# A change to a kernel

A Trainium2 kernel in raw Bass for eight cores. Each change is traced through the code before it is run; then its result is given, and at the end why.

## The inputs

From the reference program:

~~~python
kernel_name = 'mk_dlrm_tower_d1_rec_r8_9e8cac'
~~~

The reference program's inputs, by name, type and shape, before any split over the cores:

~~~text
dense_ctx: float32 [2048, 16]
ids: int32 [2048, 40]
tbl_0: float32 [12500, 32]
tbl_1: float32 [125000, 32]
tbl_2: float32 [12500, 32]
tbl_3: float32 [1250, 32]
tbl_4: float32 [125000, 32]
tbl_5: float32 [1250, 32]
tbl_6: float32 [1000, 32]
tbl_7: float32 [1250, 32]
tbl_8: float32 [1000, 32]
tbl_9: float32 [1250, 32]
tbl_10: float32 [1000, 32]
tbl_11: float32 [1000, 32]
tbl_12: float32 [1000, 32]
tbl_13: float32 [125000, 32]
tbl_14: float32 [125000, 32]
tbl_15: float32 [1000, 32]
tbl_16: float32 [12500, 32]
tbl_17: float32 [12500, 32]
tbl_18: float32 [1250, 32]
tbl_19: float32 [1000, 32]
tbl_20: float32 [12500, 32]
tbl_21: float32 [1000, 32]
tbl_22: float32 [1000, 32]
tbl_23: float32 [1000, 32]
tbl_24: float32 [125000, 32]
tbl_25: float32 [1000, 32]
tbl_26: float32 [12500, 32]
tbl_27: float32 [12500, 32]
tbl_28: float32 [125000, 32]
tbl_29: float32 [12500, 32]
tbl_30: float32 [12500, 32]
tbl_31: float32 [1000, 32]
tbl_32: float32 [1250, 32]
tbl_33: float32 [1000, 32]
tbl_34: float32 [12500, 32]
tbl_35: float32 [12500, 32]
tbl_36: float32 [1000, 32]
tbl_37: float32 [1000, 32]
tbl_38: float32 [12500, 32]
tbl_39: float32 [1000, 32]
W_top1: float32 [32, 512]
b_top1: float32 [512]
W_top2: float32 [512, 256]
b_top2: float32 [256]
W_top3: float32 [256, 1]
L0_rec_W: float32 [780, 32, 32]
L0_rec_dense_w: float32 [780, 16]
L0_rec_dense_b: float32 [16]
L0_rec_gamma: float32 [16]
L0_rec_beta: float32 [16]
~~~

## The kernel

This version passes the check below.

~~~python
from contextlib import ExitStack
import concourse.bass as bass
from concourse import mybir
F32 = mybir.dt.float32
F32R = mybir.dt.float32r
I32 = mybir.dt.int32
U16 = mybir.dt.uint16
ALU = mybir.AluOpType
ACT = mybir.ActivationFunctionType
CORES = 8
P = 128
BATCH = 2048
NB = BATCH // CORES
BT = NB // P
FIELDS = 40
E = 32
D = 16
LN_EPS = 0.001
HID1, HID2 = 512, 256
M1, M2 = HID1 // P, HID2 // P
CF = P // E
CHUNKS = FIELDS // CF
ALONE_WITH = {0: None, 2: None, 4: 2, 6: None, 8: 6}
BATCHES = [((0, 0),)]
for _J in range(1, CHUNKS):
    _slots = [(I, _J) for I in range(_J + 1)]
    if _J % 2 == 0:
        _slots.pop()
        if ALONE_WITH[_J] is not None:
            _slots += [(ALONE_WITH[_J], ALONE_WITH[_J]), (_J, _J)]
    BATCHES += [tuple(_slots[n:n + 2]) for n in range(0, len(_slots), 2)]
OPS = [[(r, I, J) for r in rs for I, J in slots if CF * I + r < CF * J + CF - 1] for slots in BATCHES for rs in ((0, 1), (2, 3))]
NO, N_BATCH = len(OPS), len(BATCHES)
FIRST_BATCH = [min(b for b in range(N_BATCH) if BATCHES[b][-1][1] == J) for J in range(CHUNKS)]
UNIT0 = [sum(len(us) for us in OPS[:o]) for o in range(NO)]
NU = sum(len(us) for us in OPS)
W_BLOCK0 = [J * (J + 1) // 2 for J in range(CHUNKS + 1)]
T_RING, PROD_RING, RED_LAG = 3, 6, 2
def tile_of(o, n):
    return (n + len(OPS[o - 1]) * (o % 2)) % CF
TILE_UNITS = [[UNIT0[o] + n for o in range(NO) for n in range(len(OPS[o])) if tile_of(o, n) == tile]
              for tile in range(CF)]
HOT_FIELDS = [6, 8, 10, 11, 12, 15, 19, 21, 22, 23, 25, 31, 33, 36, 37, 39, 3, 5, 7, 9]
GATHER_FIELDS = [f for f in range(FIELDS) if f not in HOT_FIELDS]
HOT_CHUNKS = (0, 1, 2, 4, 6)
GATHER_CHUNKS = (3, 5, 7, 8, 9)
HOT_K = {0: 8, 1: 8, 2: 8, 4: 8, 6: 10}
ONES = [(J, k) for J in HOT_CHUNKS for k in range(HOT_K[J])]
ONES_RING = 14
DVE_BEFORE = {
    (0, 0): 0, (0, 1): 0, (0, 2): 0, (0, 3): 0, (0, 4): 0, (0, 5): 0,
    (1, 0): 0, (1, 1): 0, (1, 2): 0, (1, 3): 0, (1, 4): 0, (1, 5): 0, (1, 6): 0,
    (2, 0): 2, (2, 1): 2, (2, 2): 2, (2, 3): 2, (2, 4): 2, (2, 5): 2,
    (4, 0): 4, (4, 2): 6, (4, 4): 7,
    (6, 0): 15, (6, 4): 17, (6, 8): 19,
}
ACT_ONES = [q for q, block in enumerate(ONES) if block not in DVE_BEFORE]
ROW_BLOCKS = max(HOT_K.values())
_FIELDS_OF = {J: (HOT_FIELDS[CF * HOT_CHUNKS.index(J):] if J in HOT_CHUNKS else GATHER_FIELDS[CF * GATHER_CHUNKS.index(J):])[:CF]
              for J in range(CHUNKS)}
ORDER = [f for J in range(CHUNKS) for f in _FIELDS_OF[J]]
TBL0 = {J: sum(CF * HOT_K[i] for i in HOT_CHUNKS if i < J) for J in HOT_CHUNKS}
TBL_BLOCKS = sum(CF * HOT_K[i] for i in HOT_CHUNKS)
W_CHUNKS = [0, 3, 5, 7, 8, CHUNKS]
W_PARTS = [(W_BLOCK0[a], W_BLOCK0[b]) for a, b in zip(W_CHUNKS, W_CHUNKS[1:])]
DW_CHUNKS = [0, 4, 6, 8, CHUNKS]
DW_PARTS = [(UNIT0[2 * FIRST_BATCH[a]], UNIT0[2 * FIRST_BATCH[b]] if b < CHUNKS else NU)
            for a, b in zip(DW_CHUNKS, DW_CHUNKS[1:])]
LOADS = [
    ('ids', 0), ('table', 0), ('ids', 1), ('w', 0), ('table', 1), ('ids', 2), ('table', 2), ('dw', 0), ('ident', 0),
    ('ids', 4), ('w', 1), ('gathered', 3), ('table', 4), ('ids', 6), ('dw', 1), ('w', 2),
    ('gathered', 5), ('table', 6), ('dw', 2), ('w', 3), ('gathered', 7), ('w', 4), ('dw', 3), ('const', 0),
]
ACT_COPIES = {2: 0, 4: 1}
ACT_LAST_COPIES = tuple(range(7, CHUNKS))
ACT_COLS = tuple(ACT_COPIES.values()) + ACT_LAST_COPIES
DVE_COLS = tuple(J for J in range(CHUNKS) if J not in ACT_COLS)
FIRST_SHARED = 13
SHARED = [2 * b + 1 for b in range(FIRST_SHARED, N_BATCH) if OPS[2 * b + 1][-1][0] == CF - 1]
GATHERS_LEFT = 8
COPY_RING = 3
PIECES = {b: [] for b in range(-1, N_BATCH)}
PIECES[-1] = [('pick', ONES.index((0, k))) for k in range(HOT_K[0])]
for _J in range(1, CHUNKS):
    _first, _count = FIRST_BATCH[_J - 1], FIRST_BATCH[_J] - FIRST_BATCH[_J - 1]
    if _J in GATHER_CHUNKS:
        PIECES[FIRST_BATCH[_J] - 1].append(('rows', _J))
    else:
        for _k in range(HOT_K[_J]):
            PIECES[_first + _k * _count // HOT_K[_J]].append(('pick', ONES.index((_J, _k))))
WARM_START, WARM_STATS, WARM_NORM = 22, 4, 3
def dlrm_tower(nc, dram, y_out):
    with ExitStack() as stack:
        def sb(name, shape, dt=F32):
            return stack.enter_context(nc.sbuf_tensor(name, shape, dt))
        def psum(name, shape):
            return stack.enter_context(nc.psum_tensor(name, shape, F32))
        def sem(name):
            return stack.enter_context(nc.semaphore(name))
        t_ps = psum("t_ps", [P, T_RING, 2, 2, NB])
        h_ps = psum("h_ps", [P, 512])
        plain_ps = psum("plain_ps", [P, 2, NB])
        w = sb("w", [P, W_BLOCK0[CHUNKS], P])
        dw = sb("dw", [P, NU * D])
        n_idx = len(GATHER_FIELDS) * BT
        idx = sb("idx", [P, n_idx + 2 * ROW_BLOCKS], I32)
        row_no = idx[:, n_idx:].bitcast(F32).rearrange("p (s k) -> p s k", s=2)
        x_rows = sb("x_rows", [P, len(GATHER_CHUNKS), BT, P])
        hot_ids = sb("hot_ids", [P, len(HOT_CHUNKS), CF * NB], U16)
        hot_tbl = sb("hot_tbl", [P, TBL_BLOCKS, E])
        hot_ones = sb("hot_ones", [P, ONES_RING, CF, NB])
        t_copy = sb("t_copy", [P, COPY_RING, 2, NB])
        one = sb("one", [P, 1])
        x_cols = sb("x_cols", [P, CHUNKS, NB])
        prod = sb("prod", [P, PROD_RING, CF, NB])
        ident = sb("ident", [P, P])
        warm = sb("warm", [P, NB], F32R)
        h_sb = sb("h_sb", [P, NB])
        sel_sb = sb("sel_sb", [P, D])
        sel_t = sb("sel_t", [D, P])
        centre = sb("centre", [D, P])
        sel_c = sb("sel_c", [P, P])
        stats = sb("stats", [P, BT, 6])
        mv = sb("mv", [P, BT, 2])
        eps = sb("eps", [P, 1])
        std = sb("std", [P, BT])
        inv = sb("inv", [P, BT])
        no_use, no_use2 = sb("no_use", [P, 1]), sb("no_use2", [P, 1])
        gamma_sb = sb("gamma_sb", [P, 1])
        cat_t = sb("cat_t", [P, NB])
        y_sb = sb("y_sb", [1, NB])
        b1_sb = sb("b1_sb", [P, M1])
        spare = hot_ones[:].rearrange("p q c b -> p (q c b)")
        a1 = spare[:, 0:M1 * NB].rearrange("p (m b) -> p m b", m=M1)
        a2 = spare[:, M1 * NB:(M1 + M2) * NB].rearrange("p (m b) -> p m b", m=M2)
        scaled, normed = [spare[:, (M1 + M2 + n) * NB:(M1 + M2 + n + 1) * NB] for n in (0, 1)]
        w2_sb = spare[:, 2048:2048 + M1 * HID2].rearrange("p (m h) -> p m h", m=M1)
        w1_sb = spare[:, 3072:3072 + P]
        b2_sb = sb("b2_sb", [P, M2])
        w3_sb = sb("w3_sb", [P, M2])
        s_ids = sem("s_ids")
        s_ident_in = sem("s_ident_in")
        s_dw = [sem(f"s_dw{n}") for n in range(len(DW_PARTS))]
        s_const = sem("s_const")
        s_hot_ids = {J: sem(f"s_hot_ids{J}") for J in HOT_CHUNKS}
        s_hot_tbl = {J: sem(f"s_hot_tbl{J}") for J in HOT_CHUNKS}
        s_ones_dve = sem("s_ones_dve")
        s_ones_act = sem("s_ones_act")
        s_far = sem("s_far")
        s_one = sem("s_one")
        s_sent = sem("s_sent")
        s_picked = sem("s_picked")
        s_w = [sem(f"s_w{n}") for n in range(len(W_PARTS))]
        s_x = {J: sem(f"s_x{J}") for J in GATHER_CHUNKS}
        s_warm = sem("s_warm")
        s_plain = sem("s_plain")
        s_cols_act = sem("s_cols_act")
        s_cols_dve = sem("s_cols_dve")
        s_t = sem("s_t")
        s_prod = sem("s_prod")
        s_t_copy = sem("s_t_copy")
        s_prod_pool = sem("s_prod_pool")
        s_red = sem("s_red")
        s_ones = sem("s_ones")
        s_h = sem("s_h")
        s_z = sem("s_z")
        s_eps = sem("s_eps")
        s_stats = sem("s_stats")
        s_var = sem("s_var")
        s_inv = sem("s_inv")
        s_centre = sem("s_centre")
        s_sel_c = sem("s_sel_c")
        s_centred = sem("s_centred")
        s_scaled = sem("s_scaled")
        s_inv_cols = sem("s_inv_cols")
        s_normed = sem("s_normed")
        s_std = sem("s_std")
        s_h1 = sem("s_h1")
        s_a1_act = sem("s_a1_act")
        s_a1_dve = sem("s_a1_dve")
        s_h2 = sem("s_h2")
        s_a2_act = sem("s_a2_act")
        s_a2_dve = sem("s_a2_dve")
        s_yps = sem("s_yps")
        s_y = sem("s_y")
        s_out = sem("s_out")
        CONSTS = [(sel_sb[:], "sel"), (sel_t[:], "sel_t"), (centre[:], "centre"), (gamma_sb[:], "gamma"),
                  (cat_t[:], "ctx_in"), (w1_sb, "w1"), (b1_sb[:], "b1"), (w2_sb, "w2"),
                  (b2_sb[:], "b2"), (w3_sb[:], "w3")]
        N_CONST = len(CONSTS)
        GATHERED = 16 * BT * CF
        def slots_of(o):
            n = len(OPS[o])
            if len(BATCHES[o // 2]) == 1:
                return t_ps[:, o % T_RING, 0:n, 0, :]
            return t_ps[:, o % T_RING].rearrange("p n s b -> p (n s) b")[:, 0:n, :]
        def shared_units(o):
            return sum(r == CF - 1 for r, _, _ in OPS[o]) if o in SHARED else 0
        t_banks = t_ps[:].rearrange("p o n s b -> p (o n) (s b)")
        z_ps = plain_ps[:, 0, 0:BT * D].rearrange("p (t d) -> p t d", d=D)
        sel_c_ps = plain_ps[:, 1, 0:P]
        centred_ps = t_banks[:, 0, 0:NB]
        inv_ps = t_banks[:, 1, 0:NB]
        h1_ps = [t_banks[:, 2 + m, 0:NB] for m in range(M1)]
        h2_ps = [[t_banks[:, 0, 0:P], t_banks[:, 1, 0:P]], [h_ps[:, 0:P], plain_ps[:, 0, 0:P]]]
        y_ps = [t_banks[0:1, 2, 0:P], t_banks[0:1, 3, 0:P]]
        def wait_cols(engine, n):
            if n - 1 in ACT_COLS:
                engine.wait_ge(s_cols_act, ACT_COLS.index(n - 1) + 1)
            else:
                engine.wait_ge(s_cols_dve, DVE_COLS.index(n - 1) + 1)
        block = stack.enter_context(nc.Block())
        def load(step, n):
            if step == 'ids':
                h = HOT_CHUNKS.index(n)
                nc.sync.dma_start(hot_ids[:, h, :], dram["hot_ids"][h]).then_inc(s_hot_ids[n], 16)
            elif step == 'gathered':
                nc.sync.wait_ge(s_x[n], GATHERED)
            elif step == 'ident':
                nc.sync.dma_start(ident[:, :], dram["ident"]).then_inc(s_ident_in, 16)
            elif step == 'table':
                b0, b1 = TBL0[n], TBL0[n] + CF * HOT_K[n]
                nc.sync.dma_start(hot_tbl[:, b0:b1, :].rearrange("p b e -> p (b e)"),
                                  dram["hot_tables"][:, b0 * E:b1 * E]).then_inc(s_hot_tbl[n], 16)
            elif step == 'w':
                g0, g1 = W_PARTS[n]
                nc.sync.dma_start(w[:, g0:g1, :].rearrange("p g c -> p (g c)"), dram["w"][:, g0 * P:g1 * P]).then_inc(s_w[n], 16)
            else:
                cols = slice(DW_PARTS[n][0] * D, DW_PARTS[n][1] * D)
                nc.sync.dma_start(dw[:, cols], dram["dw"][:, cols]).then_inc(s_dw[n], 16)
        @block.sync
        def _(sp):
            for step, n in LOADS:
                if step != 'const':
                    load(step, n)
                    continue
                sp.wait_ge(s_picked, len(ONES))
                for dst, src in CONSTS:
                    sp.dma_start(dst, dram[src]).then_inc(s_const, 16)
            sp.wait_ge(s_y, BT)
            sp.dma_start(y_out, y_sb[:, :]).then_inc(s_out, 16)
            sp.wait_ge(s_out, 16)
        @block.gpsimd
        def _(pool):
            def gather(at):
                n, t, c = at // (BT * CF), at // CF % BT, at % CF
                J = GATHER_CHUNKS[n]
                if at:
                    pool.wait_ge(s_sent, at)
                pool.indirect_dma_start(
                    x_rows[:, n, t, E * c:E * c + E], None, dram[f"tbl_{ORDER[CF * J + c]}"],
                    bass.IndirectOffsetOnAxis(ap=idx[:, at:at + 1], axis=0), engine_sem=s_sent,
                ).then_inc(s_x[J], 16)
            pool.wait_ge(s_ids, 16)
            for at in range(n_idx - GATHERS_LEFT):
                gather(at)
            for made, o in enumerate(SHARED):
                if made < GATHERS_LEFT:
                    gather(n_idx - GATHERS_LEFT + made)
                n, own, J = shared_units(o), len(OPS[o]) - shared_units(o), OPS[o][-1][2]
                if made == 0 or OPS[SHARED[made - 1]][-1][2] != J:
                    wait_cols(pool, J + 1)
                pool.wait_ge(s_t_copy, made + 1)
                pool.wait_ge(s_red, o + 1 - PROD_RING)
                xj = x_cols[:, J, :].rearrange("p (u b) -> p u b", u=1).to_broadcast([P, n, NB])
                nc.gpsimd.tensor_tensor(prod[:, o % PROD_RING, own:own + n, :], t_copy[:, made % COPY_RING, 0:n, :], xj,
                                        ALU.mult).then_inc(s_prod_pool, 1)
        @block.scalar
        def _(act):
            def copy_y(t):
                act.wait_ge(s_yps, t + 1)
                nc.scalar.activation(y_sb[:, t * P:t * P + P], y_ps[t], ACT.Copy).then_inc(s_y, 1)
            nc.scalar.dma_start(idx[:, :], dram["ids_in"]).then_inc(s_ids, 16)
            act.wait_ge(s_one, 1)
            nc.scalar.activation(no_use[:, :], one[:, :], ACT.Abs)
            act.wait_ge(s_ids, 16)
            for made, q in enumerate(ACT_ONES):
                J, k = ONES[q]
                if made in ACT_COPIES:
                    chunk = ACT_COPIES[made]
                    act.wait_ge(s_picked, ONES.index((chunk, HOT_K[chunk] - 1)) + 1)
                    nc.scalar.activation(x_cols[:, chunk, :], plain_ps[:, 0, :], ACT.Copy).then_inc(s_cols_act, 1)
                if made == 0 or ONES[ACT_ONES[made - 1]][0] != J:
                    act.wait_ge(s_hot_ids[J], 16)
                if q >= ONES_RING:
                    act.wait_ge(s_picked, q + 1 - ONES_RING)
                block = hot_ones[:, q % ONES_RING].rearrange("p c b -> p (c b)")
                nc.scalar.activation(block, hot_ids[:, HOT_CHUNKS.index(J), :], ACT.Abs,
                                     bias=row_no[:, 1, k:k + 1]).then_inc(s_far, 1)
                act.wait_ge(s_far, made + 1)
                nc.scalar.activation(block, block, ACT.Relu, bias=one[:, 0:1], scale=-1.0).then_inc(s_ones_act, 1)
            for J in range(BATCHES[FIRST_SHARED][-1][1], CHUNKS):
                for b in range(FIRST_BATCH[J], FIRST_BATCH[J + 1] if J + 1 < CHUNKS else N_BATCH):
                    if b == FIRST_BATCH[J] and J in ACT_LAST_COPIES:
                        act.wait_ge(s_plain, GATHER_CHUNKS.index(J) + 1)
                        nc.scalar.activation(x_cols[:, J, :], plain_ps[:, 0, :], ACT.Copy).then_inc(s_cols_act, 1)
                    o = 2 * b + 1
                    if o in SHARED:
                        n, copied = shared_units(o), SHARED.index(o)
                        act.wait_ge(s_t, o + 1)
                        if copied >= COPY_RING:
                            act.wait_ge(s_prod_pool, copied + 1 - COPY_RING)
                        nc.scalar.activation(t_copy[:, copied % COPY_RING, 0:n, :], t_ps[:, o % T_RING, 1, 0:n, :],
                                             ACT.Copy).then_inc(s_t_copy, 1)
                    if b == FIRST_BATCH[CHUNKS - 1] - 1:
                        act.wait_ge(s_eps, 1)
                        nc.scalar.activation(no_use2[:, :], eps[:, :], ACT.Sqrt)
            act.wait_ge(s_const, 16 * N_CONST)
            act.wait_ge(s_centre, 1)
            nc.scalar.activation(sel_c[:, :], sel_c_ps, ACT.Copy).then_inc(s_sel_c, 1)
            act.wait_ge(s_red, NO)
            nc.scalar.activation(h_sb[:, :], h_ps[:, 0:NB], ACT.Copy).then_inc(s_h, 1)
            act.wait_ge(s_var, 1)
            nc.scalar.activation(std[:, :], mv[:, :, 1], ACT.Sqrt, bias=eps[:, :]).then_inc(s_std, 1)
            for m in range(0, M1, 2):
                act.wait_ge(s_h1, m + 1)
                nc.scalar.activation(a1[:, m, :], h1_ps[m], ACT.Relu, bias=b1_sb[:, m:m + 1]).then_inc(s_a1_act, 1)
            for t in range(BT):
                act.wait_ge(s_h2, M2 * t + 1)
                nc.scalar.activation(a2[:, 0, t * P:t * P + P], h2_ps[t][0], ACT.Relu,
                                     bias=b2_sb[:, 0:1]).then_inc(s_a2_act, 1)
                if t:
                    copy_y(t - 1)
            copy_y(BT - 1)
        @block.vector
        def _(dve):
            nc.vector.memset(one[:, :], 1.0).then_inc(s_one, 1)
            nc.vector.memset(warm[:, :].bitcast(F32), 1.0).then_inc(s_warm, 1)
            nc.vector.memset(h_ps[:, 0:NB], 1.0).then_inc(s_ones, 1)
            nc.vector.memset(eps[:, :], LN_EPS).then_inc(s_eps, 1)
            def ones(q):
                J, k = ONES[q]
                if k == 0:
                    dve.wait_ge(s_hot_ids[J], 16)
                if q >= ONES_RING:
                    dve.wait_ge(s_picked, q + 1 - ONES_RING)
                nc.vector.tensor_scalar(hot_ones[:, q % ONES_RING].rearrange("p c b -> p (c b)"),
                                        hot_ids[:, HOT_CHUNKS.index(J), :], row_no[:, 0, k:k + 1], None,
                                        ALU.is_equal).then_inc(s_ones_dve, 1)
            dve.wait_ge(s_ids, 16)
            for o, units in enumerate(OPS):
                n, J = len(units) - shared_units(o), units[-1][2]
                for block, before in DVE_BEFORE.items():
                    if before == o:
                        ones(ONES.index(block))
                if o == 2 * FIRST_BATCH[J]:
                    if J in DVE_COLS:
                        if J in GATHER_CHUNKS:
                            dve.wait_ge(s_plain, GATHER_CHUNKS.index(J) + 1)
                        else:
                            dve.wait_ge(s_picked, ONES.index((J, HOT_K[J] - 1)) + 1)
                        nc.vector.tensor_copy(x_cols[:, J, :], plain_ps[:, 0, :]).then_inc(s_cols_dve, 1)
                    wait_cols(dve, J + 1)
                dve.wait_ge(s_t, o + 1)
                if o >= PROD_RING:
                    dve.wait_ge(s_red, o + 1 - PROD_RING)
                if units[0][2] == J:
                    xj = x_cols[:, J, :].rearrange("p (u b) -> p u b", u=1).to_broadcast([P, n, NB])
                    nc.vector.tensor_tensor(prod[:, o % PROD_RING, 0:n, :], slots_of(o)[:, 0:n, :], xj, ALU.mult).then_inc(s_prod, 1)
                    continue
                other = units[0][2]
                for u in range(0, n, 2):
                    last = nc.vector.tensor_tensor(prod[:, o % PROD_RING, u:u + 2, :], slots_of(o)[:, u:u + 2, :],
                                                   x_cols[:, other:J + 1:J - other, :], ALU.mult)
                last.then_inc(s_prod, 1)
            dve.wait_ge(s_z, 1)
            for t in range(BT):
                last = nc.vector.bn_stats(stats[:, t, :], z_ps[:, t, :])
            last.then_inc(s_stats, 1)
            dve.wait_ge(s_stats, 1)
            for t in range(BT):
                last = nc.vector.bn_aggr(mv[:, t, :], stats[:, t, :])
            last.then_inc(s_var, 1)
            dve.wait_ge(s_const, 16 * N_CONST)
            dve.wait_ge(s_centred, 1)
            nc.vector.tensor_scalar(scaled, centred_ps, gamma_sb[:, 0:1], None, ALU.mult).then_inc(s_scaled, 1)
            dve.wait_ge(s_std, 1)
            nc.vector.reciprocal(inv[:, :], std[:, :]).then_inc(s_inv, 1)
            dve.wait_ge(s_scaled, 1)
            dve.wait_ge(s_inv_cols, 1)
            nc.vector.tensor_tensor(normed, inv_ps, scaled, ALU.mult).then_inc(s_normed, 1)
            for m in range(1, M1, 2):
                dve.wait_ge(s_h1, m + 1)
                nc.vector.tensor_scalar(a1[:, m, :], h1_ps[m], b1_sb[:, m:m + 1], 0.0, ALU.add, ALU.max).then_inc(s_a1_dve, 1)
            for t in range(BT):
                dve.wait_ge(s_h2, M2 * t + 2)
                nc.vector.tensor_scalar(a2[:, 1, t * P:t * P + P], h2_ps[t][1], b2_sb[:, 1:2], 0.0, ALU.add,
                                        ALU.max).then_inc(s_a2_dve, 1)
        @block.tensor
        def _(pe):
            def keep_up(n, spare):
                for _ in range(n):
                    nc.tensor.matmul(spare, warm[:, 0:P], warm[:, :], start=True, stop=True)
            def pick(q):
                J, k = ONES[q]
                if k == 0:
                    pe.wait_ge(s_hot_tbl[J], 16)
                    if J:
                        wait_cols(pe, J)
                if (J, k) in DVE_BEFORE:
                    pe.wait_ge(s_ones_dve, sum(block in DVE_BEFORE for block in ONES[:q + 1]))
                else:
                    pe.wait_ge(s_ones_act, ACT_ONES.index(q) + 1)
                for c in range(CF):
                    last = nc.tensor.matmul(plain_ps[E * c:E * c + E, 0, :], hot_tbl[:, TBL0[J] + c * HOT_K[J] + k, :],
                                            hot_ones[:, q % ONES_RING, c, :], start=(k == 0), stop=(k == HOT_K[J] - 1),
                                            tile_position=(0, E * c))
                last.then_inc(s_picked, 1)
            def rows(J):
                if J == GATHER_CHUNKS[0]:
                    pe.wait_ge(s_ident_in, 16)
                wait_cols(pe, J)
                pe.wait_ge(s_x[J], GATHERED)
                for t in range(BT):
                    last = nc.tensor.transpose(plain_ps[:, 0, t * P:t * P + P], x_rows[:, GATHER_CHUNKS.index(J), t, :],
                                               ident[:, :])
                last.then_inc(s_plain, 1)
            def interact(b):
                slots = BATCHES[b]
                J, newest = slots[-1][1], max(I for I, _ in slots)
                pair = (2 * b, 2 * b + 1)
                for n, (first, _) in enumerate(W_PARTS):
                    if b == FIRST_BATCH[J] and W_BLOCK0[J] == first:
                        pe.wait_ge(s_w[n], 16)
                wait_cols(pe, newest + 1)
                for slot, of in enumerate(slots):
                    for o in pair:
                        if slot == 0 and o >= T_RING:
                            pe.wait_ge(s_prod, o + 1 - T_RING)
                            if o - T_RING in SHARED:
                                pe.wait_ge(s_t_copy, SHARED.index(o - T_RING) + 1)
                        for r in [r for r, I, J_of in OPS[o] if (I, J_of) == of]:
                            rows = slice(E * r, E * r + E)
                            last = nc.tensor.matmul(t_ps[:, o % T_RING, r % 2, slot, :], w[rows, W_BLOCK0[of[1]] + of[0], :],
                                                    x_cols[rows, of[0], :], start=True, stop=True, tile_position=(E * r, 0))
                        if slot == len(slots) - 1:
                            last.then_inc(s_t, 1)
            def reduce(o):
                pe.wait_ge(s_prod, o + 1)
                if o == 0:
                    pe.wait_ge(s_ones, 1)
                for part, (first, _) in enumerate(DW_PARTS):
                    if UNIT0[o] == first:
                        pe.wait_ge(s_dw[part], 16)
                for n in range(len(OPS[o])):
                    if o in SHARED and n == len(OPS[o]) - shared_units(o):
                        pe.wait_ge(s_prod_pool, SHARED.index(o) + 1)
                    u, tile = UNIT0[o] + n, tile_of(o, n)
                    last = nc.tensor.matmul(h_ps[E * tile:E * tile + D, 0:NB], dw[:, u * D:u * D + D],
                                            prod[:, o % PROD_RING, n, :], start=(u == TILE_UNITS[tile][0]),
                                            stop=(u == TILE_UNITS[tile][-1]), tile_position=(0, E * tile))
                last.then_inc(s_red, 1)
            def pieces(b):
                for piece, n in PIECES[b]:
                    if piece == 'pick':
                        pick(n)
                    else:
                        rows(n)
            pe.wait_ge(s_warm, 1)
            keep_up(WARM_START, plain_ps[:, 1, :])
            for b in range(N_BATCH):
                if b == 0:
                    pieces(-1)
                interact(b)
                if b >= RED_LAG:
                    reduce(2 * (b - RED_LAG))
                    reduce(2 * (b - RED_LAG) + 1)
                pieces(b)
            pe.wait_ge(s_const, 16 * N_CONST)
            wait_cols(pe, CHUNKS)
            nc.tensor.matmul(sel_c_ps, sel_t[:, :], centre[:, :], start=True, stop=True).then_inc(s_centre, 1)
            for o in range(2 * (N_BATCH - RED_LAG), NO):
                reduce(o)
            def output(t):
                for m in range(M2):
                    pe.wait_ge(s_a2_dve if m else s_a2_act, t + 1)
                    last = nc.tensor.matmul(y_ps[t], w3_sb[:, m:m + 1], a2[:, m, t * P:t * P + P],
                                            start=(m == 0), stop=(m == M2 - 1))
                last.then_inc(s_yps, 1)
            def first_layer(m, values, start):
                rows = slice(2 * D * m, 2 * D * m + 2 * D)
                return nc.tensor.matmul(h1_ps[m], w1_sb[rows, :], values[rows, :], start=start, stop=not start,
                                        tile_position=(2 * D * m, 0))
            for m in range(M1):
                first_layer(m, cat_t, True)
            pe.wait_ge(s_sel_c, 1)
            pe.wait_ge(s_h, 1)
            for t in range(BT):
                last = nc.tensor.matmul(z_ps[:, t, :], h_sb[:, t * P:t * P + P], sel_sb[:, :], start=True, stop=True)
            last.then_inc(s_z, 1)
            nc.tensor.matmul(centred_ps, sel_c[:, :], h_sb[:, :], start=True, stop=True).then_inc(s_centred, 1)
            keep_up(WARM_STATS, h_ps[:, NB:2 * NB])
            pe.wait_ge(s_inv, 1)
            for t in range(BT):
                last = nc.tensor.matmul(inv_ps[:, t * P:t * P + P], inv[:, t:t + 1].to_broadcast([P, P]), ident[:, :],
                                        start=True, stop=True)
            last.then_inc(s_inv_cols, 1)
            keep_up(WARM_NORM, h_ps[:, NB:2 * NB])
            pe.wait_ge(s_normed, 1)
            for m in range(M1):
                first_layer(m, normed, False).then_inc(s_h1, 1)
            for t in range(BT):
                rows = slice(t * P, t * P + P)
                for q in range(M1):
                    if t == 0:
                        pe.wait_ge(s_a1_dve if q % 2 else s_a1_act, q // 2 + 1)
                    for m in range(M2):
                        last = nc.tensor.matmul(h2_ps[t][m], w2_sb[:, q, m * P:m * P + P], a1[:, q, rows],
                                                start=(q == 0), stop=(q == M1 - 1))
                        if q == M1 - 1:
                            last.then_inc(s_h2, 1)
                if t:
                    output(t - 1)
            output(BT - 1)
def kernel(**inputs):
    import numpy as np
    from concourse.bass_utils import run_bass_kernel_spmd
    nc = bass.Bass("TRN2", target_bir_lowering=False)
    x = {n: np.ascontiguousarray(a) for n, a in inputs.items()}
    assert all(x[f"tbl_{f}"].shape[0] <= P * HOT_K[J] for J in HOT_CHUNKS for f in _FIELDS_OF[J])
    ids = x["ids"][:, ORDER].reshape(CORES, BT, P, CHUNKS, CF)
    low = np.ascontiguousarray(ids).view(np.uint16)[..., 0::2]
    low = low.reshape(CORES, BT, P, CHUNKS, CF)
    hot_ids = low[:, :, :, list(HOT_CHUNKS)].transpose(0, 3, 4, 1, 2).reshape(CORES, len(HOT_CHUNKS), 1, CF * NB)
    hot_ids = np.repeat(hot_ids, P, axis=2)
    ids = ids[:, :, :, list(GATHER_CHUNKS)].transpose(0, 2, 3, 1, 4).reshape(CORES, P, len(GATHER_FIELDS) * BT)
    beta = np.broadcast_to(x["L0_rec_beta"].reshape(D, 1), (CORES, D, NB))
    ctx = np.tile(np.concatenate([beta, x["dense_ctx"].reshape(CORES, NB, D).transpose(0, 2, 1)], axis=1), (1, M1, 1))
    pair = {}
    for i in range(FIELDS):
        for j in range(i + 1, FIELDS):
            pair[i, j] = len(pair)
    w = np.zeros((CF, E, W_BLOCK0[CHUNKS], CF, E), np.float32)
    dw_units = np.zeros((CF, NU, D), np.float32)
    for o, units in enumerate(OPS):
        for n, (r, I, J) in enumerate(units):
            for c in range(CF):
                if CF * I + r < CF * J + c:
                    a, b = ORDER[CF * I + r], ORDER[CF * J + c]
                    p = pair[min(a, b), max(a, b)]
                    w[r, :, W_BLOCK0[J] + I, c] = x["L0_rec_W"][p] if a < b else x["L0_rec_W"][p].T
                    dw_units[c, UNIT0[o] + n] = x["L0_rec_dense_w"][p]
    dw = np.repeat(dw_units.reshape(CF, NU * D), E, axis=0)
    hot_tables = np.zeros((TBL_BLOCKS, P, E), np.float32)
    for J in HOT_CHUNKS:
        for c, f in enumerate(_FIELDS_OF[J]):
            rows = np.zeros((HOT_K[J] * P, E), np.float32)
            rows[:x[f"tbl_{f}"].shape[0]] = x[f"tbl_{f}"]
            b0 = TBL0[J] + c * HOT_K[J]
            hot_tables[b0:b0 + HOT_K[J]] = rows.reshape(HOT_K[J], P, E)
    hot_tables = hot_tables.transpose(1, 0, 2).reshape(P, TBL_BLOCKS * E)
    row_no = np.arange(P * ROW_BLOCKS, dtype=np.float32).reshape(ROW_BLOCKS, P).T
    row_no = np.ascontiguousarray(np.concatenate([row_no, -row_no], axis=1))
    sel = np.zeros((P, D), np.float32)
    for r in range(CF):
        sel[E * r:E * r + D] = np.eye(D, dtype=np.float32)
    sel[D] = x["L0_rec_dense_b"]
    centre, gamma = np.zeros((D, P), np.float32), np.zeros((P, 1), np.float32)
    for m in range(M1):
        centre[:, 2 * D * m:2 * D * m + D] = np.eye(D) - 1 / D
        gamma[2 * D * m:2 * D * m + D, 0] = x["L0_rec_gamma"].reshape(D)
    shared = {
        **{f"tbl_{f}": x[f"tbl_{f}"] for f in GATHER_FIELDS}, "hot_tables": hot_tables,
        "w": w.reshape(P, -1), "dw": dw, "sel": sel, "sel_t": sel.T, "centre": centre,
        "gamma": gamma,
        "w1": x["W_top1"].reshape(2 * D, M1, P).transpose(1, 0, 2).reshape(P, P), "b1": x["b_top1"].reshape(M1, P).T,
        "w2": x["W_top2"].reshape(M1, P, HID2).transpose(1, 0, 2), "b2": x["b_top2"].reshape(M2, P).T,
        "w3": x["W_top3"].reshape(M2, P).T, "ident": np.eye(P, dtype=np.float32),
    }
    shared = {n: np.ascontiguousarray(a) for n, a in shared.items()}
    by_core = [{**shared, "ids_in": np.ascontiguousarray(np.concatenate([ids[c], row_no.view(np.int32)], axis=1)),
                "hot_ids": np.ascontiguousarray(hot_ids[c]), "ctx_in": np.ascontiguousarray(ctx[c])}
               for c in range(CORES)]
    dram = {n: nc.dram_tensor(f"{n}_dram", a.shape, mybir.dt.from_np(a.dtype), kind="ExternalInput").ap()
            for n, a in by_core[0].items()}
    y = nc.dram_tensor("y", (1, NB), F32, kind="ExternalOutput").ap()
    dlrm_tower(nc, dram, y)
    r = run_bass_kernel_spmd(nc, [{f"{n}_dram": a for n, a in arrays.items()} for arrays in by_core],
                             core_ids=list(range(CORES)))
    return np.concatenate([r.results[c]["y"].reshape(NB, 1) for c in range(CORES)])
~~~

## The check

Each version is built for the chip and then run in the instruction-level simulator with its race detector on. The run must end, and the outputs must be finite and agree with the reference within bounds. A version can fail by a data race, a semaphore race, a deadlock, NaN or inf, wrong values, a read of memory that it has not written, or a refusal by the build. The simulator fills memory that was never written with NaN and refuses most reads of bytes that still belong to an earlier tile.

## Change 1, to the kernel above

~~~diff
--- before.py
+++ after.py
@@ -29,7 +29,9 @@
         if ALONE_WITH[_J] is not None:
             _slots += [(ALONE_WITH[_J], ALONE_WITH[_J]), (_J, _J)]
     BATCHES += [tuple(_slots[n:n + 2]) for n in range(0, len(_slots), 2)]
-OPS = [[(r, I, J) for r in rs for I, J in slots if CF * I + r < CF * J + CF - 1] for slots in BATCHES for rs in ((0, 1), (2, 3))]
+ROWS = ((0, 3), (1, 2))
+BANK = {r: n for rs in ROWS for n, r in enumerate(rs)}
+OPS = [[(r, I, J) for r in rs for I, J in slots if CF * I + r < CF * J + CF - 1] for slots in BATCHES for rs in ROWS]
 NO, N_BATCH = len(OPS), len(BATCHES)
 FIRST_BATCH = [min(b for b in range(N_BATCH) if BATCHES[b][-1][1] == J) for J in range(CHUNKS)]
 UNIT0 = [sum(len(us) for us in OPS[:o]) for o in range(NO)]
@@ -50,7 +52,7 @@
 DVE_BEFORE = {
     (0, 0): 0, (0, 1): 0, (0, 2): 0, (0, 3): 0, (0, 4): 0, (0, 5): 0,
     (1, 0): 0, (1, 1): 0, (1, 2): 0, (1, 3): 0, (1, 4): 0, (1, 5): 0, (1, 6): 0,
-    (2, 0): 2, (2, 1): 2, (2, 2): 2, (2, 3): 2, (2, 4): 2, (2, 5): 2,
+    (2, 0): 0, (2, 1): 0, (2, 2): 0, (2, 3): 0, (2, 4): 0, (2, 5): 0,
     (4, 0): 4, (4, 2): 6, (4, 4): 7,
     (6, 0): 15, (6, 4): 17, (6, 8): 19,
 }
@@ -67,28 +69,28 @@
 DW_PARTS = [(UNIT0[2 * FIRST_BATCH[a]], UNIT0[2 * FIRST_BATCH[b]] if b < CHUNKS else NU)
             for a, b in zip(DW_CHUNKS, DW_CHUNKS[1:])]
 LOADS = [
-    ('ids', 0), ('table', 0), ('ids', 1), ('w', 0), ('table', 1), ('ids', 2), ('table', 2), ('dw', 0), ('ident', 0),
+    ('ids', 0), ('table', 0), ('ids', 1), ('table', 1), ('w', 0), ('ids', 2), ('table', 2), ('dw', 0), ('ident', 0),
     ('ids', 4), ('w', 1), ('gathered', 3), ('table', 4), ('ids', 6), ('dw', 1), ('w', 2),
     ('gathered', 5), ('table', 6), ('dw', 2), ('w', 3), ('gathered', 7), ('w', 4), ('dw', 3), ('const', 0),
 ]
-ACT_COPIES = {2: 0, 4: 1}
+ACT_COPIES = {3: 0, 5: 1}
 ACT_LAST_COPIES = tuple(range(7, CHUNKS))
 ACT_COLS = tuple(ACT_COPIES.values()) + ACT_LAST_COPIES
 DVE_COLS = tuple(J for J in range(CHUNKS) if J not in ACT_COLS)
-FIRST_SHARED = 13
-SHARED = [2 * b + 1 for b in range(FIRST_SHARED, N_BATCH) if OPS[2 * b + 1][-1][0] == CF - 1]
-GATHERS_LEFT = 8
+FIRST_SHARED = 19
+SHARED = [2 * b for b in range(FIRST_SHARED, N_BATCH) if OPS[2 * b][-1][0] == CF - 1]
 COPY_RING = 3
 PIECES = {b: [] for b in range(-1, N_BATCH)}
-PIECES[-1] = [('pick', ONES.index((0, k))) for k in range(HOT_K[0])]
-for _J in range(1, CHUNKS):
+PIECES[-1] = [('pick', ONES.index((J, k))) for J in (0, 1) for k in range(HOT_K[J])]
+PIECES[0] = [('pick', ONES.index((2, k))) for k in range(HOT_K[2])]
+for _J in range(3, CHUNKS):
     _first, _count = FIRST_BATCH[_J - 1], FIRST_BATCH[_J] - FIRST_BATCH[_J - 1]
     if _J in GATHER_CHUNKS:
         PIECES[FIRST_BATCH[_J] - 1].append(('rows', _J))
     else:
         for _k in range(HOT_K[_J]):
             PIECES[_first + _k * _count // HOT_K[_J]].append(('pick', ONES.index((_J, _k))))
-WARM_START, WARM_STATS, WARM_NORM = 22, 4, 3
+WARM_START, WARM_STATS, WARM_NORM = 30, 4, 3
 def dlrm_tower(nc, dram, y_out):
     with ExitStack() as stack:
         def sb(name, shape, dt=F32):
@@ -252,11 +254,9 @@
                     bass.IndirectOffsetOnAxis(ap=idx[:, at:at + 1], axis=0), engine_sem=s_sent,
                 ).then_inc(s_x[J], 16)
             pool.wait_ge(s_ids, 16)
-            for at in range(n_idx - GATHERS_LEFT):
+            for at in range(n_idx):
                 gather(at)
             for made, o in enumerate(SHARED):
-                if made < GATHERS_LEFT:
-                    gather(n_idx - GATHERS_LEFT + made)
                 n, own, J = shared_units(o), len(OPS[o]) - shared_units(o), OPS[o][-1][2]
                 if made == 0 or OPS[SHARED[made - 1]][-1][2] != J:
                     wait_cols(pool, J + 1)
@@ -279,7 +279,7 @@
                 if made in ACT_COPIES:
                     chunk = ACT_COPIES[made]
                     act.wait_ge(s_picked, ONES.index((chunk, HOT_K[chunk] - 1)) + 1)
-                    nc.scalar.activation(x_cols[:, chunk, :], plain_ps[:, 0, :], ACT.Copy).then_inc(s_cols_act, 1)
+                    nc.scalar.activation(x_cols[:, chunk, :], plain_ps[:, chunk % 2, :], ACT.Copy).then_inc(s_cols_act, 1)
                 if made == 0 or ONES[ACT_ONES[made - 1]][0] != J:
                     act.wait_ge(s_hot_ids[J], 16)
                 if q >= ONES_RING:
@@ -289,12 +289,12 @@
                                      bias=row_no[:, 1, k:k + 1]).then_inc(s_far, 1)
                 act.wait_ge(s_far, made + 1)
                 nc.scalar.activation(block, block, ACT.Relu, bias=one[:, 0:1], scale=-1.0).then_inc(s_ones_act, 1)
-            for J in range(BATCHES[FIRST_SHARED][-1][1], CHUNKS):
+            for J in range(ACT_LAST_COPIES[0], CHUNKS):
                 for b in range(FIRST_BATCH[J], FIRST_BATCH[J + 1] if J + 1 < CHUNKS else N_BATCH):
                     if b == FIRST_BATCH[J] and J in ACT_LAST_COPIES:
                         act.wait_ge(s_plain, GATHER_CHUNKS.index(J) + 1)
-                        nc.scalar.activation(x_cols[:, J, :], plain_ps[:, 0, :], ACT.Copy).then_inc(s_cols_act, 1)
-                    o = 2 * b + 1
+                        nc.scalar.activation(x_cols[:, J, :], plain_ps[:, J % 2, :], ACT.Copy).then_inc(s_cols_act, 1)
+                    o = 2 * b
                     if o in SHARED:
                         n, copied = shared_units(o), SHARED.index(o)
                         act.wait_ge(s_t, o + 1)
@@ -349,7 +349,7 @@
                             dve.wait_ge(s_plain, GATHER_CHUNKS.index(J) + 1)
                         else:
                             dve.wait_ge(s_picked, ONES.index((J, HOT_K[J] - 1)) + 1)
-                        nc.vector.tensor_copy(x_cols[:, J, :], plain_ps[:, 0, :]).then_inc(s_cols_dve, 1)
+                        nc.vector.tensor_copy(x_cols[:, J, :], plain_ps[:, J % 2, :]).then_inc(s_cols_dve, 1)
                     wait_cols(dve, J + 1)
                 dve.wait_ge(s_t, o + 1)
                 if o >= PROD_RING:
@@ -395,24 +395,24 @@
                 J, k = ONES[q]
                 if k == 0:
                     pe.wait_ge(s_hot_tbl[J], 16)
-                    if J:
-                        wait_cols(pe, J)
+                    if J >= 2:
+                        wait_cols(pe, J - 1)
                 if (J, k) in DVE_BEFORE:
                     pe.wait_ge(s_ones_dve, sum(block in DVE_BEFORE for block in ONES[:q + 1]))
                 else:
                     pe.wait_ge(s_ones_act, ACT_ONES.index(q) + 1)
                 for c in range(CF):
-                    last = nc.tensor.matmul(plain_ps[E * c:E * c + E, 0, :], hot_tbl[:, TBL0[J] + c * HOT_K[J] + k, :],
+                    last = nc.tensor.matmul(plain_ps[E * c:E * c + E, J % 2, :], hot_tbl[:, TBL0[J] + c * HOT_K[J] + k, :],
                                             hot_ones[:, q % ONES_RING, c, :], start=(k == 0), stop=(k == HOT_K[J] - 1),
                                             tile_position=(0, E * c))
                 last.then_inc(s_picked, 1)
             def rows(J):
                 if J == GATHER_CHUNKS[0]:
                     pe.wait_ge(s_ident_in, 16)
-                wait_cols(pe, J)
+                wait_cols(pe, J - 1)
                 pe.wait_ge(s_x[J], GATHERED)
                 for t in range(BT):
-                    last = nc.tensor.transpose(plain_ps[:, 0, t * P:t * P + P], x_rows[:, GATHER_CHUNKS.index(J), t, :],
+                    last = nc.tensor.transpose(plain_ps[:, J % 2, t * P:t * P + P], x_rows[:, GATHER_CHUNKS.index(J), t, :],
                                                ident[:, :])
                 last.then_inc(s_plain, 1)
             def interact(b):
@@ -431,7 +431,7 @@
                                 pe.wait_ge(s_t_copy, SHARED.index(o - T_RING) + 1)
                         for r in [r for r, I, J_of in OPS[o] if (I, J_of) == of]:
                             rows = slice(E * r, E * r + E)
-                            last = nc.tensor.matmul(t_ps[:, o % T_RING, r % 2, slot, :], w[rows, W_BLOCK0[of[1]] + of[0], :],
+                            last = nc.tensor.matmul(t_ps[:, o % T_RING, BANK[r], slot, :], w[rows, W_BLOCK0[of[1]] + of[0], :],
                                                     x_cols[rows, of[0], :], start=True, stop=True, tile_position=(E * r, 0))
                         if slot == len(slots) - 1:
                             last.then_inc(s_t, 1)
~~~

### Trace

1. The diff, hunk by hunk.
- `ROWS`, `BANK`, `OPS`: even ops take rows 0 and 3, odd ops rows 1 and 2. This touches units, `tile_of`, `dw` and the `t_ps` banks.
- `DVE_BEFORE`: the (2,k) blocks move to op 0.
- `LOADS`: table 1 now comes before w 0.
- `ACT_COPIES` becomes {3: 0, 5: 1}.
- `FIRST_SHARED` becomes 19, `SHARED` holds even ops, and `GATHERS_LEFT` is gone.
- `PIECES`: chunks 0 and 1 before batch 0, chunk 2 after batch 0, later chunks as before.
- `WARM_START` becomes 30.
- Pool issues all gathers first.
- ACT and DVE copies read `plain_ps[:, J % 2, :]`. `pick` and `rows` write that half and wait for chunk J-2 only.
- `interact` writes bank `BANK[r]`.

2. Batches by hand: J=0 is b0, J=1 b1, J=2 b2, J=3 b3-4, J=4 b5-7, J=5 b8-10, J=6 b11-13, J=7 b14-17, J=8 b18-22, J=9 b23-27. That makes 28 batches and 56 ops. `ACT_COLS` is (0,1,7,8,9) and `DVE_COLS` is (2..6).

3. Do the new rows still match `slots_of`? Op 0 has only (0,0,0), one unit in bank 0. Op 1 has rows 1 and 2 in banks 0 and 1. For slots (0,1),(1,1), the even op has r0 twice and r3 once. Flattened positions 0, 1, 2 are bank 0 slots 0 and 1, then bank 1 slot 0, which agrees. For (2,2),(4,4) the even op has n=2 and the odd op n=4. Both suit `for u in range(0, n, 2)`. Row tiles 0 and 3 write different banks, and so do 1 and 2. The host builds `w` and `dw_units` from `OPS`, so the data follows.

4. Does every reduce tile still start once? Op 0 uses tile 0, op 1 tiles 1 and 2, op 2 tiles 0, 1, 2, and op 3 tiles 3, 0, 1, 2. `start=(u == TILE_UNITS[tile][0])` is derived from the same function, and the tiles are separate quadrants. The arithmetic holds.

5. Shared ops: b=19 gives o=38 with r3 units 2, own 2. ACT reads `t_ps[:, o % T_RING, 1, 0:n, :]` (bank 1) while DVE reads bank 0. For b=22, slots (6,6),(8,8), the last unit is r=0, so it is not shared. For b=27, only (3,8,9) is shared: own 2, n 1, position 2. ACT's loop starts at J=7 and reaches b=19 after the chunk 8 copy at b=18. Slot reuse waits for `s_prod` and, through `o - T_RING in SHARED`, for `s_t_copy`. Pool waits for `s_t_copy`, `s_red` and the column copy. These orders are kept.

6. Could the early ones deadlock? DVE at op 0 makes (2,0)..(2,5), q=16..21, waiting for `s_picked` 3..8. PE's `pieces(-1)` makes picks 0..15, whose blocks come earlier from DVE, or from ACT for (0,6), (0,7), (1,7). (1,7) is q=15 and waits for 2. ACT's third-index copy waits for 8, then q=22 waits for 9 and q=23 for 10. The chunk 1 copy waits for 16. All are reached by `pieces(-1)` without either later copy. `pick` for chunk 2 waits for chunk 0's copy, and `interact(1)` for chunk 1's. DVE's chunk 2 copy at op 4 waits for 24, which `pieces(0)` supplies. (4,0), q=24, waits for 11. No cycle appears. The load swap adds no wait ahead of ids 2.

7. Are the halves protected by address? Chunk J reuses the half of J-2. `wait_cols(pe, J - 1)` waits for the copy of chunk J-2 in both `pick` (J>=2) and `rows`. Warm-up writes half 1 on PE itself, before chunk 1's `start=True`. Byte overlap is closed.

8. Do the halves also share has_written bits? `plain_ps` is `[P, 2, NB]` F32: 2 × 256 × 4 = 2048 bytes, exactly one bank (6 for `t_ps`, 1 for `h_ps`, 1 here, 8 in all). A `start` in one half clears the bits of the other. Picks 0 finish before picks 1, picks 1 before picks 2, rows 3 after picks 2, picks 4 in b3-4, rows 5 at b7, picks 6 in b8-10. No two groups are open at once, so no sum is lost.

9. The same size raises another question: may PE write one half while another engine reads the other? The Trainium skill on PSUM says any two engines touching one bank and quadrant collide even at disjoint columns, and the guard must be by bank. Chunk 0: ACT waits `s_picked >= 8`, then reads `plain_ps[:, 0, :]` over all partitions. PE's pick 8 is (1,0). `if J >= 2` skips its column wait. It needs `s_hot_tbl[1]` and `s_ones_dve` 7, neither of which depends on ACT's copy. Later picks up to (1,7) need at most `s_ones_act` 3, whose producer (made=2) precedes the copy on ACT. So eight rounds of four matmuls into `plain_ps[..., 1, :]`, all four quadrants, are unordered with the ACT read of half 0.

10. Does anything else order them? The matmuls increment `s_picked`, and ACT waits only for 8. `wait_cols(pe, 1)` first comes in `interact(0)`, after all of `pieces(-1)`. Nothing closes it. In the earlier code `if J: wait_cols(pe, J)` did.

11. It repeats. Chunk 2's picks wait for chunk 0's copy while ACT may still read chunk 1. `rows(3)` waits for chunk 1's copy while DVE reads chunk 2 from half 0. The later `rows` calls are alike wherever no `interact` wait intervenes. At the end, `wait_cols(pe, CHUNKS)` still covers the write of `sel_c_ps`.

12. Weighing: rows, units, shared ops, rings and semaphore counts hold. The one fault is the two-half buffer inside a single bank, met first at chunk 0's copy against chunk 1's picks. Values would be right by address, so the forecast is a PSUM bank conflict reported as a race. What doubt remains is whether the detector judges by bank.

Verdict before the run: it fails with a data race (chance of passing: 12 in 100).

### Result

The version failed with a data race.

~~~text
PsumBankConflict: PSUM bank conflict (core 0): Activation READ(plain_ps) and the earlier PE WRITE(plain_ps) both use PSUM bank 7, partitions 0-31, and nothing orders them: the earlier instruction is PE instruction #71 and engine Activation is only synchronized with PE instructions through #62.
Prior Instruction I-702 :  PE Matmult out=[dt.float32@plain_ps_set+256:[[512, 32], [1, 256]]] in=[dt.float32@hot_ones_set+10240:[[14336, 128], [1, 256]], dt.float32@hot_tbl_set+1088:[[5376, 128], [1, 32]]] start_tensor_calc=False stop_tensor_calc=False tile_size=(128, 32) tile_position=(0, 0) 
Current Instruction I-250 : ACT Activation out=[dt.float32@x_cols_set:[[2560, 128], [1, 256]]] in=[dt.float32@plain_ps_set:[[512, 128], [1, 256]], 0, 1, 0] func=ActivationFunctionType.Copy  update:S[s_cols_act]++1
~~~

## Trying a fix

Steps 9 to 11 found it. I-702, PE #71, offsets 1088 and 10240, is pick (1,2), c=0, into half 1; I-250 is ACT's chunk 0 copy, synchronized through #62, pick (0,7). The eight banks are taken, so both column waits must name chunk J-1.

~~~diff
--- before.py
+++ after.py
@@ -396,6 +396,6 @@
                 if k == 0:
                     pe.wait_ge(s_hot_tbl[J], 16)
-                    if J >= 2:
-                        wait_cols(pe, J - 1)
+                    if J:
+                        wait_cols(pe, J)
                 if (J, k) in DVE_BEFORE:
                     pe.wait_ge(s_ones_dve, sum(block in DVE_BEFORE for block in ONES[:q + 1]))
@@ -410,5 +410,5 @@
                 if J == GATHER_CHUNKS[0]:
                     pe.wait_ge(s_ident_in, 16)
-                wait_cols(pe, J - 1)
+                wait_cols(pe, J)
                 pe.wait_ge(s_x[J], GATHERED)
                 for t in range(BT):
~~~

Every pick group and transpose now follows the previous chunk's copy, so bank 7 never has a reader beside PE. The new risk is deadlock: chunk 0's copy follows only (0,6), (0,7) and (1,7), the last needing two picks; chunk 1's follows (2,6) and (2,7), needing nine and ten. Chunk 2's DVE copy needs 24 picks and batches 0 and 1, all ahead of rows 3. No cycle appears; a hidden fault in the row pairing remains possible. Chance of passing: 92 in 100.

The patched version passed the check.

The pass confirms that waiting for chunk J-1's copy cures the fault without a deadlock; the patched version was not run on a chip. It gives up the overlap of one chunk's picks or transposes with the previous copy, so `J % 2` no longer buys any. "must" is too strong: before `interact(1)` a `t_ps` bank of op 2 is idle and could hold chunk 1. Neither hunk was tested alone.

## Why change 1 failed

The rule comes from the message and from the Trainium skill's PSUM page: two engines on one bank and quadrant conflict even at disjoint columns. Before the change, `if J: wait_cols(pe, J)` and the same wait in `rows` put every write after the previous chunk's copy. That page reports hardware errors and wrong reads from real overlap, so on a chip the copy of chunk 0 could read wrong values when the two accesses meet in time (not run).

The trace in hindsight. The forecast was right. Steps 8 to 10 decided it: the 2048-byte sum, then the unordered ACT read of half 0 against picks (1,0) to (1,7). The message's pair lies inside that range. The result settles step 12's doubt whether the detector judges by bank: it reports the bank and partitions 0-31. The further pairs in step 11, chunk 1's copy against chunk 2's picks and chunk 2's copy against `rows(3)`, are not named by the message and were not run to a report. Step 11 does not list two more pairs that are open in the same way: DVE's copy of chunk 3 against pick (4,0), and its copy of chunk 5 against pick (6,0). The patched version orders all of these, since `pick` and `rows` wait with `wait_cols(pe, J)`.

To carry over. When a PSUM buffer is split into halves so that one engine may write while another reads, add up its bytes: where the halves lie inside one 2 KiB bank and both engines touch the same 32-partition quadrant, the read and the write must be ordered, whatever the columns.
